# A change to a kernel

A Trainium2 kernel in raw Bass. Each change is traced through the code before it is run; then its result is given, and at the end why.

## The inputs

From the reference program:

~~~python
kernel_name = 'mk_xattn_ffn_d4_seqx_r8_3784f4'
~~~

The reference program's inputs, by name, type and shape:

~~~text
x: float32 [8, 256, 128]
ctx_1024: float32 [8, 512, 128]
fside_BxS2_0: float32 [8, 512]
mask_Bx1xSxS2_ik0: int32 [8, 1, 256, 512]
mask_BxS2_bf1: bool [8, 512]
L0_ffn_router_w: float32 [16, 128]
L0_ffn_router_b: float32 [16]
L0_ffn_w1: float32 [512, 128]
L0_ffn_b1: float32 [512]
L0_ffn_w2: float32 [128, 512]
L0_ffn_b2: float32 [128]
L1_xattn_Wv: float32 [128, 128]
L1_xattn_Wk: float32 [128, 128]
L1_xattn_Wq: float32 [128, 128]
L1_xattn_Wo: float32 [128, 128]
L1_xattn_bo: float32 [128]
L1_ffn_norm1_w: float32 [128]
L1_ffn_w1: float32 [512, 128]
L1_ffn_act_scale: float32 [1]
L1_ffn_act_bias: float32 [1]
L1_ffn_norm2_w: float32 [512]
L1_ffn_w2: float32 [128, 512]
L2_xattn_Wq: float32 [1024, 128]
L2_xattn_Wkv: float32 [2048, 128]
L2_xattn_Wout: float32 [128, 1024]
L2_xattn_b_out: float32 [128]
L2_ffn_wqkv: float32 [2, 128, 1536]
L2_ffn_q_scale: float32 [2, 64]
L2_ffn_k_scale: float32 [2, 64]
L2_ffn_wo: float32 [2, 512, 128]
L2_ffn_ln_g: float32 [2, 128]
L2_ffn_ln_b: float32 [2, 128]
L2_ffn_w1: float32 [2, 128, 682]
L2_ffn_b1: float32 [2, 682]
L2_ffn_w2: float32 [2, 341, 128]
L2_ffn_b2: float32 [2, 128]
L3_xattn_wq: float32 [128, 128]
L3_xattn_bq: float32 [128]
L3_xattn_wk: float32 [128, 128]
L3_xattn_bk: float32 [128]
L3_xattn_wv: float32 [128, 128]
L3_xattn_bv: float32 [128]
L3_xattn_wo: float32 [128, 128]
L3_xattn_bo: float32 [128]
L3_ffn_clip_x: float32 [1]
L3_ffn_clip_down: float32 [1]
L3_ffn_w_gate: float32 [352, 128]
L3_ffn_w_up: float32 [352, 128]
L3_ffn_w_down: float32 [128, 352]
~~~

## The kernel

This version passes the check below. Parts that the changes do not touch are left out, as marked.

~~~python
import numpy as np
import concourse.bass as bass
from concourse import mybir
from contextlib import ExitStack
F32 = mybir.dt.float32
BF16 = mybir.dt.bfloat16
I32 = mybir.dt.int32
U8 = mybir.dt.uint8
ACT = mybir.ActivationFunctionType
ALU = mybir.AluOpType
AX = mybir.AxisListType
P = 128
B = 8
D = 128
S = 256
# ... lines 16 to 27 left out
        self.before = 0
# ... lines 29 to 59 left out
class Machine:
    def __init__(self, nc, ctx, dram):
# ... lines 62 to 160 left out
        self.step = sig("step")
        self.act_step = sig("act_step")
# ... lines 163 to 165 left out
        self.consts = {}
def sbuf(m, ctx, name, shape, dt=F32):
    return ctx.enter_context(m.nc.sbuf_tensor(name, shape, dt))
def psum(m, ctx, name, shape, dt=F32):
    return ctx.enter_context(m.nc.psum_tensor(name, shape, dt))
# ... lines 171 to 175 left out
def load_constants(m, ctx):
    nc, d = m.nc, m.dram
    widths = dict(CONSTS)
    c = sbuf(m, ctx, "consts", [P, sum(widths.values())])
    m.consts_bf = sbuf(m, ctx, "consts_bf", [P, sum(widths[n] for n in CONSTS_BF)], BF16)
    at = at_bf = 0
    for name, w in CONSTS:
        m.consts[name] = c[:, at:at + w]
        if name == CONSTS_BF[0]:
            m.consts_source = c[:, at:at + m.consts_bf.shape[1]]
        if name in CONSTS_BF:
            m.consts[name + "_bf"] = m.consts_bf[:, at_bf:at_bf + w]
            at_bf += w
        at += w
    with nc.Block() as block:
        @block.sync
        def _(sp):
            sp.dma_start(m.x, d["x"].rearrange("(t p) d -> p t d", p=P)).then_inc(m.loaded.sem, 16)
            sp.dma_start(c[:, 0:FIRST_CONSTS], d["consts"][:, 0:FIRST_CONSTS]).then_inc(m.loaded.sem, 16)
            sp.dma_start(c[:, FIRST_CONSTS:], d["consts"][:, FIRST_CONSTS:]).then_inc(m.tables_loaded.sem, 16)
# ... lines 196 to 212 left out
class Norm:
# ... lines 214 to 243 left out
    def pool(self, pool, b):
        m, half = self.m, self.tiles // 2
        for w in range(2):
            pool.wait_ge(*m.var_eps.after(2 * b + w + 1))
            pool.tensor_tensor(self.rs[:, w * half:w * half + half], self.ve[:, w * half:w * half + half],
                               m.consts["minus_half"][:, 0:half], ALU.pow).then_inc(m.row_rstd.sem, 1)
# ... lines 250 to 253 left out
def l0_cross_attention(m):
    nc, d, x, k = m.nc, m.dram, m.x, m.consts
    with ExitStack() as ctx:
        sb = lambda name, shape, dt=F32: sbuf(m, ctx, f"{name}_l0x", shape, dt)
# ... lines 258 to 270 left out
        y_ps = [psum(m, ctx, f"y_ps{u}_l0x", [P, TPB * D]) for u in range(2)]
        with nc.Block() as block:
# ... lines 273 to 284 left out
                pool.memset(xnT[:, B * S:], 0.0).then_inc(m.zeroed.sem, 1)
                norm.pool(pool, 0)
            @block.vector
            def _(dve):
                norm.vector(dve, 0, 0, lambda j: x[:, j, :])
                def find_max(b, u, j):
                    dve.wait_ge(*m.scores_ready.after(TPB * b + j + 1))
                    dve.tensor_reduce(nmax[:, u, j:j + 1], s_ps[j][:], AX.X, ALU.max, negate=True).then_inc(m.max_ready.sem, 1)
                for j in range(TPB):
                    find_max(0, 0, j)
                with dve.Fori(0, PAIRS) as i:
                    for u in range(2):
                        b = 2 * i + u
                        for j in range(TPB):
                            dve.wait_ge(*m.turned.after(TPB * b + j + 1))
                            dve.tensor_copy(pT[j][:].rearrange("p c t -> p (c t)"), t_ps[j][:]).then_inc(m.turned_copied.sem, 1)
                            find_max(b + 1, 1 - u, j)
                        dve.wait_ge(*m.probs_ready.after(TPB * b + TPB))
                        dve.reciprocal(inv[:, u, :], sums[:, u, :]).then_inc(m.sums_inverted.sem, 1)
                        dve.wait_ge(*m.sums_inverted.after(b + 1))
                        dve.wait_ge(*m.pv_done.after(b + 1))
                        for j in range(TPB):
                            ins = dve.scalar_tensor_tensor(out=x[:, TPB * b + j, :], in0=y_ps[u][:, j * D:(j + 1) * D],
                                                           scalar=inv[:, u, j:j + 1], in1=x[:, TPB * b + j, :],
                                                           op0=ALU.mult, op1=ALU.add)
                        ins.then_inc(m.pv_copied.sem, 1)
                dve.wait_ge(*m.pv_copied.after(B))
            @block.scalar
            def _(act):
                turn_all(m, None, act, ring, first, None, xnT)
                def exponential(b, u, j):
                    act.wait_ge(*m.max_ready.after(TPB * b + j + 1))
                    act.activation(probs[j][:], s_ps[j][:], ACT.Exp, bias=nmax[:, u, j:j + 1],
                                   accum_out=sums[:, u, j:j + 1]).then_inc(m.probs_ready.sem, 1)
                act.wait_ge(*m.zeroed.after(1))
                for f in range(TURNS):
                    act.wait_ge(*ring.empty(*first(f)))
                for b in range(2):
                    act.activation(xs[b][:], xnT[:, b * S:(b + 1) * S], ACT.Copy).then_inc(m.h_moved.sem, 1)
                for j in range(TPB):
                    exponential(0, 0, j)
                with act.Fori(0, PAIRS) as i:
                    for u in range(2):
                        b = 2 * i + u
                        act.activation(xs[u][:], xnT[:, bass.ds((b + 2) * S, S)], ACT.Copy).then_inc(m.h_moved.sem, 1)
                        for j in range(TPB):
                            exponential(b + 1, 1 - u, j)
            @block.tensor
            def _(pe):
                turn_all(m, pe, None, ring, first, norm.xn[0], None)
                def scores(i, u, j):
                    b = 2 * i + u
                    if j == 0:
                        pe.wait_ge(*m.h_moved.after(b + 1))
                    pe.matmul(s_ps[j][:], xs[u][:, j * P:(j + 1) * P], ctxT[:, bass.ds(b * KV, KV)], start=True, stop=True)\
                        .then_inc(m.scores_ready.sem, 1)
                pe.wait_ge(*m.streamed[0].after(32))
                for j in range(TPB):
                    scores(0, 0, j)
                with pe.Fori(0, PAIRS) as i:
                    for u in range(2):
                        b = 2 * i + u
                        pe.wait_ge(*m.streamed[1 - u].after(32 * (i + u + 1)))
                        for j in range(TPB):
                            pe.wait_ge(*m.probs_ready.after(TPB * b + j + 1))
                            pe.wait_ge(*m.turned_copied.after(TPB * b + j - 1))
                            for c in range(CPB):
                                ins = pe.transpose(t_ps[j][:, c * P:(c + 1) * P], probs[j][:, c * P:(c + 1) * P], k["ident"])
                            ins.then_inc(m.turned.sem, 1)
                            scores(i + u, 1 - u, j)
                        pe.wait_ge(*m.pv_copied.after(b - 1))
                        for j in range(TPB):
                            pe.wait_ge(*m.turned_copied.after(TPB * b + j + 1))
                            for c in range(CPB):
                                ins = pe.matmul(y_ps[u][:, j * D:(j + 1) * D], pT[j][:, c, :], rows[:, bass.ds(CPB * b + c, 1), :],
                                                start=(c == 0), stop=(c == CPB - 1))
                        ins.then_inc(m.pv_done.sem, 1)
        norm.close(1)
        ring.close()
        for s, n in ((m.streamed[0], 32 * (PAIRS + 1)), (m.streamed[1], 32 * PAIRS), (m.zeroed, 1), (m.h_moved, B + 2),
# ... lines 365 to 370 stand in the diff
        if pe is not None:
            pe.wait_ge(*m.normed.after(4 * f + 4))
            pe.wait_ge(*ring.free(*at))
            for j in range(4):
                ins = pe.transpose(ring.bank(*at[1:])[:, j * P:(j + 1) * P], src[:, 4 * f + j, :], m.consts["ident"])
            ins.then_inc(ring.fills(*at[1:]), 1)
        if act is not None:
            act.wait_ge(*ring.full(*at))
            act.activation(dst[:, f * 512:(f + 1) * 512], ring.bank(*at[1:])[:], ACT.Copy).then_inc(ring.drains(*at[1:]), 1)
def l0_block_ffn(m):
    nc, d, x, k = m.nc, m.dram, m.x, m.consts
    pairs = m.first_pairs = FirstPairs(m)
    m.first_bits = FirstBits(m, pairs)
    keys = m.first_keys = FirstKeys(m, "l1x", biased=False)
    keys.takes(d["L1_xattn_Wk"])
    NB, TOP, HC = 16, 4, 4
    LOW, CHOSEN = -3.0e38, 3.0e38
    T, BT = B * S, 512
    STEPS, TS = T // BT, BT // P
    with ExitStack() as ctx:
        sb = lambda name, shape, dt=F32: sbuf(m, ctx, f"{name}_l0f", shape, dt)
        norm = Norm(m, ctx, NT, "l0f", buffers=1)
        router, router_b = sb("router", [P, NB]), sb("router_b", [P, NB])
        w1, b1 = sb("w1", [P, HC * P]), sb("b1", [P, HC])
        w2, b2 = sb("w2", [P, HC, D]), sb("b2", [P, 1])
        xnT = sb("xnT", [P, T])
        logits = sb("logits", [P, NT, NB + TOP])
        top = sb("top", [P, NT, 8])
        marked = sb("marked", [P, NT, NB + TOP])
        chosen, chosenT = sb("chosen", [P, NT, NB], BF16), sb("chosenT", [P, T], BF16)
        hT = sb("hT", [P, HC, T])
        yT = [sb(f"yT{u}", [P, BT]) for u in range(2)]
        TURNS = NT // 4
        LOGIT, HID = TURNS, 0
        CHOICE = STEPS * HC
        SPREAD = CHOICE + 2
        ring = Ring([psum(m, ctx, f"ring{n}_l0f", [P, BT]) for n in range(4)], m.filled, m.drained, HC // 2, lead=TURNS + 1)
        first = lambda f: (0, 0, f - ring.lead)
        yT_ps = [psum(m, ctx, f"yT_ps{u}_l0f", [P, BT]) for u in range(2)]
        y_ps = [psum(m, ctx, f"y_ps{u}_l0f", [P, BT]) for u in range(2)]
        assert STEPS == PAIRS
        with nc.Block() as block:
            @block.sync
            def _(sp):
                for dst, src in ((router[:], d["L0_ffn_router_w"]), (router_b[:], d["L0_ffn_router_b"][0].partition_broadcast(P)), (w1[:], d["L0_ffn_w1"]),
                                 (b2[:], d["L0_ffn_b2"].rearrange("o (p n) -> (o p) n", n=1)),
                                 (w2[:], d["L0_ffn_w2"].rearrange("(c p) d -> p c d", p=P))):
                    sp.dma_start(dst, src).then_inc(m.loaded.sem, 16)
                for c in range(HC):
                    sp.dma_start(b1[:, c:c + 1], d["L0_ffn_b1"][0, c * P:(c + 1) * P].rearrange("(p o) -> p o", o=1))\
                        .then_inc(m.loaded.sem, 16)
                keys.load(sp)
                keys.move(sp)
                sp.wait_ge(*m.loaded.after(16 * (5 + HC)))
            @block.gpsimd
            def _(pool):
                pool.memset(chosenT[:], 0.0).then_inc(m.zeroed.sem, 1)
                norm.pool(pool, 0)
                keys.gpsimd(pool)
            @block.vector
            def _(dve):
                norm.vector(dve, 0, 0, lambda j: x[:, j, :])
                dve.memset(logits[:, :, NB:], LOW).then_inc(m.step.sem, 1)
                at = first(LOGIT)
                dve.wait_ge(*ring.full(*at))
                dve.wait_ge(*m.loaded.after(16 * (5 + HC)))
                dve.tensor_tensor(logits[:, :, 0:NB], ring.bank(*at[1:])[:, 0:NT * NB].rearrange("p (t n) -> p t n", n=NB),
                                  router_b[:].unsqueeze(1).to_broadcast([P, NT, NB]), ALU.add)\
                    .then_inc(ring.drains(*at[1:]), 1)
                dve.wait_ge(*m.step.after(1))
                dve.wait_ge(*ring.empty(*at))
                dve.sem_inc(m.passed.sem, 1)
                for j in range(NT):
                    dve.max(top[:, j, :], logits[:, j, 0:NB]).then_inc(m.step.sem, 1)
                dve.wait_ge(*m.step.after(NT + 1))
                dve.tensor_copy(top[:, :, TOP:], logits[:, :, NB:]).then_inc(m.step.sem, 1)
                dve.wait_ge(*m.step.after(NT + 2))
                dve.sem_inc(m.passed.sem, 1)
                for j in range(NT):
                    dve.match_replace(marked[:, j, :], top[:, j, :], logits[:, j, :], CHOSEN).then_inc(m.step.sem, 1)
                dve.wait_ge(*m.step.after(2 * NT + 2))
                dve.tensor_scalar(chosen[:], marked[:, :, 0:NB], CHOSEN, None, ALU.is_equal).then_inc(m.mask_ready.sem, 1)
                for c in range(HC):
                    dve.wait_ge(*ring.empty(STEPS - 1, 0, HID + c))
                with dve.Fori(0, STEPS) as i:
                    for c in range(HC):
                        cols = hT[:, c, bass.ds(i * BT, BT)]
                        dve.wait_ge(*ring.full(i, 0, SPREAD + c))
                        dve.tensor_tensor(cols, ring.bank(0, SPREAD + c)[:], cols, ALU.mult).then_inc(ring.drains(0, SPREAD + c), 1)
                with dve.Fori(0, STEPS // 2) as i:
                    for u in range(2):
                        dve.wait_ge(*m.turned.after(2 * i + u + 1))
                        tiles = x[:, bass.ds(TS * (2 * i + u), TS), :]
                        dve.tensor_tensor(tiles, y_ps[u][:].rearrange("p (t d) -> p t d", d=D), tiles, ALU.add)\
                            .then_inc(m.x_updated.sem, 1)
                dve.wait_ge(*m.x_updated.after(STEPS))
            @block.scalar
            def _(act):
                turn_all(m, None, act, ring, first, None, xnT)
                keys.scalar(act, [t[:] for t in y_ps])
                act.wait_ge(*m.loaded.after(16 * (5 + HC)))
                with act.Fori(0, STEPS) as i:
                    for c in range(HC):
                        act.wait_ge(*ring.full(i, 0, HID + c))
                        act.activation(hT[:, c, bass.ds(i * BT, BT)], ring.bank(0, HID + c)[:], ACT.Relu, bias=b1[:, c:c + 1])\
                            .then_inc(ring.drains(0, HID + c), 1)
                act.wait_ge(*m.zeroed.after(1))
                for w in range(2):
                    act.wait_ge(*ring.full(0, 0, CHOICE + w))
                    act.activation(chosenT[0:NB, w * T // 2:(w + 1) * T // 2], ring.bank(0, CHOICE + w)[0:NB, :].bitcast(BF16), ACT.Copy)\
                        .then_inc(ring.drains(0, CHOICE + w), 1)
                with act.Fori(0, STEPS // 2) as i:
                    for u in range(2):
                        act.wait_ge(*m.pv_done.after(2 * i + u + 1))
# ... lines 485 to 490 stand in the diff
                at = first(LOGIT)
                pe.wait_ge(*ring.free(*at))
                for f in range(TURNS):
                    pe.wait_ge(*ring.empty(*first(f)))
                for j in range(NT):
                    out = ring.bank(*at[1:])[:, j * NB:(j + 1) * NB]
                    ins = pe.matmul(out, xnT[:, j * P:(j + 1) * P], router[:], start=True, stop=True)
                ins.then_inc(ring.fills(*at[1:]), 1)
                with pe.Fori(0, STEPS) as i:
                    for c in range(HC):
                        pe.wait_ge(*ring.free(i, 0, HID + c))
                        pe.matmul(ring.bank(0, HID + c)[:], w1[:, c * P:(c + 1) * P], xnT[:, bass.ds(i * BT, BT)], start=True, stop=True)\
                            .then_inc(ring.fills(0, HID + c), 1)
                pe.wait_ge(*m.mask_ready.after(1))
                for w in range(2):
                    at = (0, 0, CHOICE + w)
                    pe.wait_ge(*ring.free(*at))
                    bank = ring.bank(*at[1:])[:].bitcast(BF16)
                    for j in range(NT // 2):
                        ins = pe.transpose(bank[0:NB, j * P:(j + 1) * P], chosen[:, w * NT // 2 + j, :], k["ident_bf"])
                    ins.then_inc(ring.fills(*at[1:]), 1)
                for w in range(2):
                    pe.wait_ge(*ring.empty(0, 0, CHOICE + w))
                with pe.Fori(0, STEPS) as i:
                    for c in range(HC):
                        pe.wait_ge(*ring.free(i, 0, SPREAD + c))
                        pe.matmul(ring.bank(0, SPREAD + c)[:], k["spread4_bf"][:, c * P:(c + 1) * P], chosenT[:, bass.ds(i * BT, BT)],
                                  start=True, stop=True).then_inc(ring.fills(0, SPREAD + c), 1)
                with pe.Fori(0, STEPS // 2) as i:
                    for u in range(2):
                        for c in range(HC):
                            pe.wait_ge(*ring.empty(2 * i + u, 0, SPREAD + c))
                        for c in range(HC):
                            ins = pe.matmul(yT_ps[u][:], w2[:, c, :], hT[:, c, bass.ds((2 * i + u) * BT, BT)], start=(c == 0),
                                            stop=(c == HC - 1))
                        ins.then_inc(m.pv_done.sem, 1)
                    for u in range(2):
                        pe.wait_ge(*m.pv_copied.after(2 * i + u + 1))
                        pe.wait_ge(*m.x_updated.after(2 * i))
                        pe.wait_ge(*m.first_keys_copied.after(2))
                        for t in range(TS):
                            ins = pe.transpose(y_ps[u][:, t * D:(t + 1) * D], yT[u][:, t * P:(t + 1) * P], k["ident"])
                        ins.then_inc(m.turned.sem, 1)
        keys.close()
        norm.close(1)
        ring.close(2 + STEPS * HC)
        for s, n in ((m.loaded, 16 * (5 + HC)), (m.step, 2 * NT + 2), (m.zeroed, 1), (m.mask_ready, 1), (m.pv_done, STEPS), (m.pv_copied, STEPS),
                     (m.turned, STEPS), (m.x_updated, STEPS)):
            s.before += n
def split_parts(eng, step, at, src, dst, left, nothing, done):
    eng.tensor_tensor(dst(0), src, nothing, ALU.add).then_inc(step.sem, 1)
    eng.wait_ge(*step.after(at + 1))
    eng.tensor_tensor(left, src, dst(0), ALU.subtract).then_inc(step.sem, 1)
    eng.wait_ge(*step.after(at + 2))
    eng.tensor_tensor(dst(1), left, nothing, ALU.add).then_inc(step.sem, 1)
    eng.wait_ge(*step.after(at + 3))
    eng.tensor_tensor(dst(2), left, dst(1), ALU.subtract).then_inc(done.sem, 1)
class FirstKeys:
    STACK = [(0, 0, 0), (8, 0, 1), (16, 1, 0), (24, 1, 1), (32, 0, 2), (40, 2, 0)]
    def __init__(self, m, tag, biased):
        self.held = ExitStack()
        sb = lambda name, shape, dt=F32: sbuf(m, self.held, f"{name}_{tag}_first", shape, dt)
        self.m = m
        self.wk, self.bk, self.ctxT = sb("wk", [P, P]), sb("bk", [P, 1]), sb("ctxT", [P, 2 * KV])
        self.k_all, self.rest, self.zero = sb("k_all", [P, 2, KV]), sb("rest", [P, KV + S]), sb("zero", [P, KV])
        self.parts, self.parts_b1 = sb("parts", [P, 3, KV + S], BF16), sb("parts_b1", [P, 3, KV], BF16)
        self.split_of = [self.parts, self.parts_b1]
        self.kT = [sb(f"kT{b}", [P, HEADS // 2, KV], BF16) for b in range(2)]
        if biased:
            self.kb, self.kb_rest, self.kb_parts = sb("kb", [B, KV]), sb("kb_rest", [B, KV]), sb("kb_parts", [B, 3, KV], BF16)
            self.kb_rows = sb("kb_rows", [3 * B, KV], BF16)
        self.ones = sb("ones", [3, KV], BF16)
    def takes(self, wk, bk=None, key_bias=None):
        self.w, self.b, self.key_bias = wk, bk, key_bias
        self.loads = 32 + (16 if bk is not None else 0)
        self.moves = 16 * (2 * len(self.STACK) + (4 if key_bias is not None else 2))
        self.ones_row = 51 if key_bias is not None else 48
        m = self.m
        self.split = [m.first_keys_split.after(b + 1) for b in range(2)]
        self.all_split = self.split[1]
# ... lines 571 to 641 left out
def pair_attention(m, tag, wq, wk, wv, wo, bo, bq=None, bk=None, bv=None, mask=None, mask_t=None, key_bias=None, follow=None):
    nc, d, x, k = m.nc, m.dram, m.x, m.consts
    HD, PP = D // HEADS, HEADS // 2
    T = B * PP
# ... lines 646 to 672 left out
    with ExitStack() as ctx:
        sb = lambda name, shape, dt=F32: sbuf(m, ctx, f"{name}_{tag}", shape, dt)
# ... lines 675 to 729 left out
        with nc.Block() as block:
# ... lines 731 to 1043 left out
            def _(pe):
                def fill(job, b, half):
# ... lines 1046 to 1065 left out
                    if job == MX:
                        pe.wait_ge(*m.max_split.after(2 * b + half + 1))
                        for j in range(TPB):
                            ins = pe.matmul(misc[0:24, j * P:(j + 1) * P], mparts[:, j].rearrange("p w r n -> p (w r n)"), k["ident_bf"],
# ... lines 1070 to 1082 left out
                def mask_scores(t, j):
# ... lines 1084 to 1088 left out
                    for w in range(2):
                        pe.matmul(st_ps[j][:, w, :], k["ident_bf"], maskT_b[b % 2][:, 2 * j:2 * j + 2, :].rearrange("p c t -> p (c t)"),
# ... lines 1091 to 1173 left out
class FirstPairs:
    def __init__(self, m):
        self.held = ExitStack()
        sb = lambda name, shape, dt=F32: sbuf(m, self.held, f"{name}_l2x_first", shape, dt)
# ... lines 1178 to 1180 left out
    def extend(self):
        sb = lambda name, shape, dt=F32: sbuf(self.m, self.held, f"{name}_l2x_first", shape, dt)
# ... lines 1183 to 1204 left out
class FirstBits:
# ... lines 1206 to 1226 left out
    def power(self, pool, b):
        m, cols = self.m, slice(TPB * b, TPB * (b + 1))
        pool.wait_ge(*m.out_eps.after(b + 1))
        pool.tensor_tensor(self.rs[:, cols], self.ve[:, cols], m.consts["minus_half"][:, 0:TPB], ALU.pow).then_inc(m.out_rstd.sem, 1)
    def square_power(self, pool, b):
        m, cols = self.m, slice(TPB * b, TPB * (b + 1))
        pool.wait_ge(*m.bits_squares.after(b + 1))
        pool.tensor_tensor(self.rr[:, cols], self.ms[:, cols], m.consts["minus_half"][:, 0:TPB], ALU.pow).then_inc(m.bits_powers.sem, 1)
# ... lines 1235 to 1295 left out
class FirstLocal:
    SHIFT, TURN, QK, V = 0, 1, 2, 2 + 2 * TPB
    JOBS = V + TPB
    def __init__(self, m, pairs):
        NH, HD = 8, 64
        self.held = ExitStack()
        sb = lambda name, shape, dt=F32: sbuf(m, self.held, f"{name}_l2a_first", shape, dt)
# ... lines 1303 to 1320 left out
    def fill(self, pe, n, out, empty):
        m, k = self.m, self.m.consts
# ... lines 1323 to 1350 left out
    def power(self, pool, j):
        m, cols = self.m, slice(j * 2 * self.NH, (j + 1) * 2 * self.NH)
        pool.wait_ge(*m.local_squares_ready.after(j + 1))
        pool.tensor_tensor(self.rn[:, cols], self.ssc[:, cols], m.consts["minus_half"][:, 0:2 * self.NH], ALU.pow).then_inc(m.local_powers.sem, 1)
    def tables(self, dve):
        m, k, HD = self.m, self.m.consts, self.HD
# ... lines 1357 to 1398 left out
def wide_attention(m):
    nc, d, x, k = m.nc, m.dram, m.x, m.consts
# ... lines 1401 to 1423 left out
    before = [(XT, 0, 0), (Q, 0, 0)]
# ... lines 1425 to 1429 left out
    with ExitStack() as ctx:
        sb = lambda name, shape, dt=F32: sbuf(m, ctx, f"{name}_l2x", shape, dt)
# ... lines 1432 to 1449 left out
        inv_rest, nothing = sb("inv_rest", [P, TPB * HEADS]), sb("nothing", [P, TPB * HEADS])
# ... lines 1451 to 1459 left out
        bank = lambda job: ring[number[job] % RING]
# ... lines 1461 to 1473 left out
        with nc.Block() as block:
# ... lines 1475 to 1680 left out
            def _(pe):
                def fill(job):
# ... lines 1683 to 1728 left out
                    if f == SUMS:
                        for j in range(TPB):
                            ins = pe.matmul(out[0:3 * HEADS, j * P:(j + 1) * P], inv_parts[:, j].rearrange("p r h -> p (r h)"), k["ident_bf"],
# ... lines 1732 to 1795 left out
class FirstQuant:
    I, QMAX = 352, 127.0
    ROWS = [min(P, 352 - c * P) for c in range(-(-352 // P))]
    NC, LAST = len(ROWS), ROWS[-1]
    def __init__(self, m):
        local, NC, I = m.local, self.NC, self.I
# ... lines 1802 to 1809 left out
        def cut(*shape):
            size = int(np.prod(shape))
            piece = m.first_pairs.wq[:, at[0]:at[0] + size]
            at[0] += size
            return piece if len(shape) == 1 else piece.rearrange("p (a b) -> p a b", b=shape[-1])
# ... lines 1815 to 1827 left out
        m, x, step = self.m, self.m.x, self.m.quant_step
# ... lines 1829 to 1850 left out
    def weights(self, dve, part):
        m, w, wd, NC, LAST, QMAX = self.m, self.w, self.wd, self.NC, self.LAST, self.QMAX
        wscale, dscale = self.wscale, self.dscale
        rows = lambda n, c: w[0:self.ROWS[c], n, c, :]
        step = m.quant_step
# ... lines 1856 to 1890 left out
        if part == 7 + 2 * NC:
            dve.tensor_scalar(self.diag, m.consts["ident"], dscale, None, ALU.mult).then_inc(m.quant_ready.sem, 1)
    def power(self, pool, b):
        m, cols = self.m, slice(TPB * b, TPB * (b + 1))
        pool.wait_ge(*m.out_eps.after(b + 1))
        pool.tensor_tensor(self.rs[:, cols], self.ve[:, cols], m.consts["minus_half"][:, 0:TPB], ALU.pow).then_inc(m.out_rstd.sem, 1)
# ... lines 1897 to 1899 left out
        m, NC = self.m, self.NC
# ... lines 1901 to 1908 left out
def l1_bit_ffn(m):
    nc, d, x, k = m.nc, m.dram, m.x, m.consts
# ... lines 1911 to 1913 left out
    TS = NT // STEPS
# ... lines 1915 to 1917 left out
    with ExitStack() as ctx:
        sb = lambda name, shape, dt=F32: sbuf(m, ctx, f"{name}_l1f", shape, dt)
# ... lines 1920 to 1931 left out
        y_ps = psum(m, ctx, "y_ps_l1f", [P, TS * D])
# ... lines 1933 to 1941 left out
        with nc.Block() as block:
# ... lines 1943 to 1961 left out
            def _(dve):
# ... lines 1963 to 1989 left out
                def add_output(i):
                    dve.wait_ge(*m.pv_done.after(i + 1))
                    dve.wait_ge(*m.scales_ready.after(2 + i + 1))
                    for j in range(TS):
                        t = TS * i + j
                        ins = dve.scalar_tensor_tensor(out=x[:, t, :], in0=y_ps[:, j * D:(j + 1) * D], scalar=cc[:, t:t + 1], in1=x[:, t, :],
# ... lines 1996 to 2082 left out
            def _(pe):
                def turn_inputs(f):
# ... lines 2085 to 2087 left out
                    for j in range(TS):
                        ins = pe.transpose(t_ps[f % 2][:].bitcast(BF16)[:, j * P:(j + 1) * P], bits.xq[:, TS * f + j, :], k["ident_bf"])
# ... lines 2090 to 2106 left out
                def turn_hidden(i):
                    pe.wait_ge(*m.hidden_quantised.after(i + 1))
                    for u in range(2):
                        pe.wait_ge(*m.turned_copied.after(2 * i + u + 3))
                        for j in range(2):
                            for c in range(HC):
                                ins = pe.transpose(t_ps[u][:].bitcast(BF16)[:, (j * HC + c) * P:(j * HC + c + 1) * P],
                                                   hq[:, TS * i + 2 * u + j, c * P:(c + 1) * P], k["ident_bf"])
                        ins.then_inc(m.turned.sem, 1)
                def output(i):
                    if i:
                        pe.wait_ge(*m.x_updated.after(i))
                    for u in range(2):
                        pe.wait_ge(*m.turned_copied.after(4 + 2 * i + u + 1))
                        for j in range(2):
                            t = 2 * u + j
                            for c in range(HC):
                                ins = pe.matmul(y_ps[:, t * D:(t + 1) * D], hqT[:, TS * i + t, c * P:(c + 1) * P],
# ... lines 2125 to 2158 left out
def shift_tokens(m, pe, dve, act, ring, first, hb):
    x, k = m.x, m.consts
# ... lines 2161 to 2165 left out
        bank = ring.bank(*at[1:])[:].rearrange("p (t e) -> p t e", e=half)
# ... lines 2167 to 2174 left out
def local_attention(m, layer):
    nc, d, x, k = m.nc, m.dram, m.x, m.consts
# ... lines 2177 to 2202 left out
    with ExitStack() as ctx:
        sb = lambda name, shape, dt=F32: sbuf(m, ctx, f"{name}_l2a{layer}", shape, dt)
# ... lines 2205 to 2215 left out
        inv, inv_rest, nothing = [sb(n, [P, TPB * NH]) for n in ("inv", "inv_rest", "nothing")]
# ... lines 2217 to 2242 left out
        with nc.Block() as block:
# ... lines 2244 to 2466 left out
            def _(pe):
                def fill(i, u, f, at, prepares=None, unused=False):
# ... lines 2469 to 2494 left out
                    elif f == SUMS:
                        pe.wait_ge(*m.inv_split.after(b + 1))
                        pe.wait_ge(*ring.free(*at))
                        for j in range(TPB):
                            ins = pe.matmul(bank[0:3 * HEADS, j * P:(j + 1) * P], inv_parts[:, j].rearrange("p r h -> p (r h)"), k["ident_bf"],
# ... lines 2500 to 2592 left out
def gelu_ffn(m, layer, total=None):
    nc, d, x, k = m.nc, m.dram, m.x, m.consts
# ... lines 2595 to 2600 left out
    NC = len(ROWS)
    T, BT = B * S, 512
    NB, TB = T // BT, BT // P
    RING = 4
    half = D // 2
    with ExitStack() as ctx:
        sb = lambda name, shape, dt=F32: sbuf(m, ctx, f"{name}_l2f{layer}", shape, dt)
# ... lines 2608 to 2617 left out
        gate = sb("gate", [P, NC, BT])
        prod = sb("prod", [P, NC, T])
        ring = [psum(m, ctx, f"ring{n}_l2f{layer}", [P, BT]) for n in range(RING)]
        turn_ps = [psum(m, ctx, f"turn_ps{u}_l2f{layer}", [P, BT]) for u in range(2)]
        y_ps = [psum(m, ctx, f"y_ps{u}_l2f{layer}", [P, BT]) for u in range(2)]
# ... lines 2623 to 2631 left out
        bank = lambda n: ring[n % RING]
# ... lines 2633 to 2638 left out
        cols = lambda i: slice(BT * i, BT * (i + 1))
        with nc.Block() as block:
# ... lines 2641 to 2668 left out
            def _(dve):
# ... lines 2670 to 2693 left out
                def add_output(i):
                    dve.wait_ge(*m.bias_added.after(i + 1))
                    dve.wait_ge(*m.pv_done.after(i + 1))
                    dve.tensor_tensor(x[:, tiles(i), :], y_ps[i % 2][:].rearrange("p (t d) -> p t d", d=D), x[:, tiles(i), :], ALU.add)\
# ... lines 2698 to 2736 left out
            def _(act):
# ... lines 2738 to 2760 left out
                for i in range(NB):
# ... lines 2762 to 2769 left out
                    if keys and i == 0:
                        keys.scalar(act, [t[:] for t in y_ps])
            @block.tensor
            def _(pe):
# ... lines 2774 to 2788 left out
                def output(i):
# ... lines 2790 to 2797 left out
                    for t in range(TB):
                        for c, r in enumerate(ROWS):
                            ins = pe.matmul(y_ps[i % 2][:, t * D:(t + 1) * D], prod[0:r, c, (TB * i + t) * P:(TB * i + t + 1) * P], w2[0:r, c, :],
# ... lines 2801 to 2815 left out
                for i in range(NB):
# ... lines 2817 to 2824 left out
                    if keys and i == 0:
                        keys.tensor(pe, [t[:] for t in y_ps])
# ... lines 2827 to 2848 left out
def l3_quantised_ffn(m):
    nc, d, x, k = m.nc, m.dram, m.x, m.consts
    quant = m.first_quant
    I, ROWS, NC, LAST, QMAX = quant.I, quant.ROWS, quant.NC, quant.LAST, quant.QMAX
    T, BT = B * S, 512
    NB, TB = T // BT, BT // P
    with ExitStack() as ctx:
        sb = lambda name, shape, dt=F32: sbuf(m, ctx, f"{name}_l3f", shape, dt)
# ... lines 2857 to 2863 left out
        gate = [sb(f"gate{c}", [P, BT]) for c in range(NC)]
        hT, hq = sb("hT", [P, NB, NC, BT]), sb("hq", [P, NB, NC, BT], BF16)
        part = [sb(f"part{u}", [P, TB, D]) for u in range(2)]
        g_ps = [psum(m, ctx, f"g_ps{c}_l3f", [P, BT]) for c in range(NC)]
        u_ps = [psum(m, ctx, f"u_ps{c}_l3f", [P, BT]) for c in range(NC)]
        y_ps = [psum(m, ctx, f"y_ps{u}_l3f", [P, BT]) for u in range(2)]
        w_bank, wd_bank, d_bank, max_banks = g_ps[0], g_ps[1], g_ps[2], (y_ps[1], y_ps[0])
        SCALED = 10
        with nc.Block() as block:
# ... lines 2873 to 2881 left out
            def _(dve):
# ... lines 2883 to 2902 left out
                def hidden(n):
                    for c, r in enumerate(ROWS):
                        dve.wait_ge(*m.gate_ready.after(NC * n + c + 1))
                        dve.scalar_tensor_tensor(out=hT[0:r, n, c, :], in0=u_ps[c][0:r, :], scalar=hscale[0:r, 1, c:c + 1],
# ... lines 2907 to 2916 left out
                def add_output(n):
# ... lines 2918 to 2921 left out
                    dve.tensor_tensor(part[u][:], y_ps[u][:].rearrange("p (t d) -> p t d", d=D),
# ... lines 2923 to 2926 left out
                find_scale(0, quant.peaks, 0)
                dve.tensor_scalar(hscale[:], wscale, scale[:, 0:1], None, ALU.mult).then_inc(m.scales_ready.sem, 1)
                quantise(0)
                quantise(1)
                dve.wait_ge(*m.scales_ready.after(1))
                dve.wait_ge(*m.zeroed.after(1))
                for n in range(NB):
                    hidden(n)
                    if n + 2 < NB:
                        quantise(n + 2)
                    block_peak(n)
                dve.wait_ge(*m.hidden_clipped.after(NB))
                find_scale(1, tops[:], SCALED)
                dve.tensor_scalar(dB[:], d_bank[:, 0:D], scale[:, 1:2], None, ALU.mult).then_inc(m.step.sem, 1)
                for n in range(NB - 1):
                    round_hidden(n)
                dve.wait_ge(*m.step.after(SCALED + 3))
                add_output(0)
                round_hidden(NB - 1)
                for n in range(1, NB):
                    add_output(n)
                dve.wait_ge(*m.x_updated.after(NB))
            @block.scalar
            def _(act):
                act.activation(sig[:], quant.clips, ACT.Sigmoid).then_inc(m.act_step.sem, 1)
                act.activation(hT[LAST:P, :, NC - 1, :], k["ones"][LAST:P, 0:1].unsqueeze(1).to_broadcast([P - LAST, NB, BT]), ACT.Copy, scale=0.0)\
                    .then_inc(m.zeroed.sem, 1)
                act.wait_ge(*m.turned.after(1))
                act.activation(wT[:].rearrange("p n i -> p (n i)"), w_bank[:, 0:I].bitcast(BF16), ACT.Copy)\
                    .then_inc(m.turned_copied.sem, 1)
                act.wait_ge(*m.turned.after(2))
                low = (NC - 1) * D
                act.activation(wdT[:, 0:NC - 1, :].rearrange("p c d -> p (c d)"), wd_bank[:, 0:low // 2].bitcast(BF16), ACT.Copy)\
                    .then_inc(m.turned_copied.sem, 1)
                act.activation(wdT[0:LAST, NC - 1, :], wd_bank[0:LAST, low // 2:(low + D) // 2].bitcast(BF16), ACT.Copy)\
                    .then_inc(m.turned_copied.sem, 1)
                act.activation(warm[:], quant.clips, ACT.Silu).then_inc(m.act_step.sem, 1)
                def copy_turned(n):
                    act.wait_ge(*m.x_turned.after(n + 1))
                    act.activation(xqT[:, n * BT:(n + 1) * BT], y_ps[n % 2][:, 0:BT // 2].bitcast(BF16), ACT.Copy)\
                        .then_inc(m.turned_copied.sem, 1)
                copy_turned(0)
                copy_turned(1)
                act.wait_ge(*m.scales_ready.after(1))
                for n in range(NB):
                    for c, r in enumerate(ROWS):
                        act.wait_ge(*m.scores_ready.after(NC * n + c + 1))
                        if n:
                            act.wait_ge(*m.hidden_ready.after(NC * (n - 1) + c + 1))
                        act.activation(gate[c][0:r, :], g_ps[c][0:r, :], ACT.Silu, scale=hscale[0:r, 0, c:c + 1])\
                            .then_inc(m.gate_ready.sem, 1)
                    if n + 2 < NB:
                        copy_turned(n + 2)
                for n in range(NB):
                    act.wait_ge(*m.hidden_rounded.after(n + 1))
                    act.activation(hq[:, n].rearrange("p c t -> p (c t)"), hT[:, n].rearrange("p c t -> p (c t)"), ACT.Copy, bias=-MAGIC)\
                        .then_inc(m.hidden_quantised.sem, 1)
            @block.tensor
            def _(pe):
                bank = w_bank[:, 0:I].bitcast(BF16)
                for n in range(2):
                    for c, r in enumerate(ROWS):
                        ins = pe.transpose(bank[:, n * I + c * P:n * I + c * P + r], quant.wq[0:r, n, c, :], k["ident_bf"][0:r, 0:r])
                ins.then_inc(m.turned.sem, 1)
                bank = wd_bank[:, 0:NC * D // 2].bitcast(BF16)
                for c, r in enumerate(ROWS):
                    ins = pe.transpose(bank[0:r, c * D:(c + 1) * D], quant.wdq[:, c * P:c * P + r], k["ident_bf"])
                ins.then_inc(m.turned.sem, 1)
                def spread_max(n):
                    pe.wait_ge(*m.row_max.after(n + 1))
                    pe.transpose(max_banks[n][0:1, 0:P], top[:, n:n + 1], k["ident"]).then_inc(m.max_turned.sem, 1)
                    pe.wait_ge(*m.max_found.after(n + 1))
                    pe.matmul(max_banks[n][:, P:P + 1], k["ones"][0:1, :], peak[0:1, n:n + 1], start=True, stop=True)\
                        .then_inc(m.max_spread.sem, 1)
                def turn(n):
                    pe.wait_ge(*m.x_quantised.after(n + 1))
                    if n >= 2:
                        pe.wait_ge(*m.turned_copied.after(3 + n - 1))
                    bank = y_ps[n % 2][:, 0:BT // 2].bitcast(BF16)
                    for j in range(TB):
# ... lines 3007 to 3012 stand in the diff
                    pe.wait_ge(*m.turned_copied.after(3 + n + 1))
                    for c, r in enumerate(ROWS):
                        if n:
                            pe.wait_ge(*m.hidden_ready.after(NC * (n - 1) + c + 1))
                        cols = slice(n * BT, (n + 1) * BT)
                        pe.matmul(g_ps[c][0:r, :], wT[:, 0, c * P:c * P + r], xqT[:, cols], start=True, stop=True)
# ... lines 3019 to 3029 stand in the diff
                    if n >= 2:
                        pe.wait_ge(*m.pv_copied.after(n - 1))
                    for t in range(TB):
                        for c, r in enumerate(ROWS):
                            ins = pe.matmul(y_ps[u][:, t * D:(t + 1) * D], hq[0:r, n, c, t * P:(t + 1) * P],
                                            wdT[0:r, c, :], start=(c == 0), stop=(c == NC - 1))
                    ins.then_inc(m.pv_done.sem, 1)
        for s, n in ((m.loaded, 16 * NB), (m.step, SCALED + 3), (m.act_step, 2), (m.zeroed, 1), (m.turned, 2), (m.turned_copied, 3 + NB),
                     (m.row_max, 2), (m.max_turned, 2), (m.max_found, 2), (m.max_spread, 2), (m.x_quantised, NB),
                     (m.x_turned, NB), (m.scales_ready, 1), (m.scores_ready, NC * NB), (m.gate_ready, NC * NB), (m.hidden_ready, NC * NB),
                     (m.hidden_clipped, 2 * NB), (m.hidden_rounded, NB), (m.hidden_quantised, NB), (m.pv_done, NB), (m.pv_copied, NB),
                     (m.x_updated, NB)):
            s.before += n
    m.local.held.close()
    m.first_pairs.held.close()
PHASES = [l0_cross_attention, convert_constants, l0_block_ffn, l1_cross_attention, l1_bit_ffn, wide_attention,
          l2_local_transformer, l3_cross_attention, l3_quantised_ffn]
def program(nc, dram, out):
    with ExitStack() as ctx:
        m = Machine(nc, ctx, dram)
        load_constants(m, ctx)
        m.out = out
        for phase in PHASES:
            phase(m)
def shape_constants():
    f = np.float32
    c = {}
    c["ident"] = np.eye(P, dtype=f)
    c["ones"] = np.ones((P, P), f)
    c["shift"] = np.eye(P, k=1, dtype=f)
    last = np.zeros((P, P), f)
    last[P - 1, 0] = 1
    c["last"] = last
    for name, per in (("spread4", 4), ("spread2", 2)):
        groups = HEADS // per
        s = np.zeros((P, groups, P), f)
        for g in range(groups):
            for r in range(P):
                for part in range(3):
                    s[HEADS * part + per * g + r // (P // per), g, r] = 1
        c[name] = s.reshape(P, groups * P)
    c["minus_half"] = np.full((P, 64), -0.5, f)
    half = np.arange(0, 64, 2, dtype=f)
    inv_freq = (f(1.0) / f(10000.0) ** (half / f(64))).astype(f)
    t = np.arange(S, dtype=f)
    freqs = (t[:, None] * inv_freq[None, :]).astype(f)
    freqs = np.concatenate([freqs, freqs], -1)
    base = ((half + f(0.4 * 64)) / f(1.4 * 64)).astype(f)
    power = ((t - S // 2) / f(32)).astype(f)
    scale = (base[None, :] ** power[:, None]).astype(f)
    scale = np.concatenate([scale, scale], -1)
    sign = np.concatenate([-np.ones(32, f), np.ones(32, f)])
    tables = {"rot_qa": 8 * np.cos(freqs) * scale, "rot_qb": 8 * np.sin(freqs) * scale * sign,
              "rot_ka": np.cos(freqs) / scale, "rot_kb": np.sin(freqs) / scale * sign}
    for name, v in tables.items():
        c[name] = v.astype(f).reshape(TPB, P, 64).transpose(1, 0, 2).reshape(P, TPB * 64)
    i = np.arange(P)[:, None]
    band = []
    for q0, k0, n in ((0, 0, P), (P, 0, 2 * P)):
        q, j = q0 + i, k0 + np.arange(n)[None, :]
        band.append(np.where((q < j) | (q > j + 64), -1e30, 0.0))
    c["band"] = np.concatenate(band, 1)
    return np.concatenate([c[n] for n, _ in CONSTS], 1).astype(f)
def lay_out(inputs):
    i = {n: np.asarray(v) for n, v in inputs.items()}
    a = {}
    a["x"] = i["x"].reshape(B * S, D)
    ctx = np.concatenate([i["ctx_1024"], np.zeros((AHEAD, KV, D), np.float32)]).reshape(-1, D)
    a["ctx"] = ctx
    a["ctxT"] = ctx.T
    a["mask"] = i["mask_Bx1xSxS2_ik0"].reshape(-1, KV)
    a["mask_t"] = i["mask_Bx1xSxS2_ik0"][:, 0].transpose(0, 2, 1).reshape(-1, S)
    a["key_mask"] = i["mask_BxS2_bf1"].view(np.uint8).reshape(1, B * KV)
    a["time_bias"] = i["fside_BxS2_0"]
    by_parity = np.arange(D).reshape(HEADS // 2, 2, D // HEADS).transpose(1, 2, 0).reshape(-1)
    for n, v in i.items():
        if n[0] != "L":
            continue
        if n in ("L0_ffn_router_w", "L0_ffn_w1", "L0_ffn_w2", "L1_xattn_Wv", "L1_xattn_Wk", "L1_xattn_Wq", "L1_xattn_Wo",
                 "L1_ffn_w1", "L1_ffn_w2", "L2_xattn_Wq", "L2_xattn_Wout"):
# ... lines 3110 to 3118 left out
    a["consts"] = shape_constants()
    return {n: np.ascontiguousarray(v) for n, v in a.items()}
def kernel(**inputs):
# ... lines 3122 to 3125 left out
    dram = {n: nc.dram_tensor(f"in_{n}", v.shape, mybir.dt.from_np(v.dtype), kind="ExternalInput").ap()
# ... lines 3127 to 3131 left out
~~~

## The check

Each version is built for the chip and then run in the instruction-level simulator with its race detector on. The run must end, and the outputs must be finite and agree with the reference within bounds. A version can fail by a data race, a semaphore race, a deadlock, NaN or inf, wrong values, a read of memory that it has not written, or a refusal by the build. The simulator fills memory that was never written with NaN and refuses most reads of bytes that still belong to an earlier tile. The race detector takes semaphore waits and drains, with what follows from them, as order. Queue order serves between TensorE's matmuls and transposes, except in the row-tile case below; on another engine it does not order a compute instruction's write after an earlier compute instruction's read, whatever the distance. It also counts as data races, when nothing orders them, two engines on one PSUM bank and 32-partition quadrant, reads included; two matmuls from different row tiles of one tiling mode into one bank and quadrant; and two Pool instructions in which different Q7 cores both read or both write the same 16 partitions, the cores being counted from each operand's start partition. A wait on an engine's compute instruction covers its earlier compute instructions. Most reads of SBUF or PSUM bytes last written under another tensor's name are refused, padding included.

## Change 1, to the kernel above

~~~diff
--- before.py
+++ after.py
@@ -365,6 +365,10 @@
                      (m.scores_ready, NT + TPB), (m.max_ready, NT + TPB), (m.probs_ready, NT + TPB), (m.turned, NT),
                      (m.turned_copied, NT), (m.sums_inverted, B), (m.pv_done, B), (m.pv_copied, B)):
             s.before += n
+def stay_awake(m, pe, out, n):
+    k = m.consts
+    for i in range(n):
+        pe.matmul(out, k["ident_bf"], k["spread4_bf"][:, 0:out.shape[1]], start=(i == 0), stop=(i == n - 1))
 def turn_all(m, pe, act, ring, first, src, dst, at0=0):
     for f in range(NT // 4):
         at = first(at0 + f)
@@ -485,6 +489,7 @@
                         act.activation(yT[u][:], yT_ps[u][:], ACT.Identity, bias=b2[:, 0:1]).then_inc(m.pv_copied.sem, 1)
             @block.tensor
             def _(pe):
+                stay_awake(m, pe, y_ps[1][:], 11)
                 turn_all(m, pe, None, ring, first, norm.xn[0], None)
                 keys.tensor(pe, [t[:] for t in y_ps])
                 pe.wait_ge(*m.loaded.after(16 * (5 + HC)))
@@ -3007,6 +3012,7 @@
                         ins = pe.transpose(bank[:, j * P:(j + 1) * P], xq[:, TB * n + j, :], k["ident_bf"])
                     ins.then_inc(m.x_turned.sem, 1)
                 spread_max(0)
+                stay_awake(m, pe, u_ps[NC - 1][:], 4)
                 turn(0)
                 turn(1)
                 for n in range(NB):
@@ -3019,11 +3025,15 @@
                         pe.matmul(u_ps[c][0:r, :], wT[:, 1, c * P:c * P + r], xqT[:, cols], start=True, stop=True)\
                             .then_inc(m.scores_ready.sem, 1)
                     if n + 2 < NB:
+                        stay_awake(m, pe, y_ps[n % 2][:, BT // 2:BT], 12)
                         turn(n + 2)
+                stay_awake(m, pe, y_ps[0][:, BT // 2:BT], 14)
                 pe.wait_ge(*m.hidden_ready.after(NC * NB))
                 pe.matmul(d_bank[:, 0:D], k["ones"], quant.diag, start=True, stop=True)
                 pe.wait_ge(*m.turned_copied.after(3 + NB))
+                stay_awake(m, pe, y_ps[1][:, BT // 2:BT], 10)
                 spread_max(1)
+                stay_awake(m, pe, y_ps[1][:, BT // 2:BT], 20)
                 for n in range(NB):
                     u = n % 2
                     pe.wait_ge(*m.hidden_quantised.after(n + 1))
~~~

### Trace

1. The hunks in order.
 - New helper `stay_awake`: n bf16 matmuls of `ident_bf` by `spread4_bf[:, 0:out.shape[1]]` into `out`, one start/stop group, no semaphore.
 - `l0_block_ffn`, PE start: 11 into `y_ps[1]`, 512 columns.
 - `l3_quantised_ffn`: 4 into `u_ps[NC-1]` after `spread_max(0)`.
 - In the n loop: 12 into `y_ps[n % 2][:, 256:512]` before `turn(n + 2)`. After the loop: 14 into `y_ps[0][:, 256:512]`.
 - Around `spread_max(1)`: 10 and then 20 into `y_ps[1][:, 256:512]`.

2. Operand legality. Both operands are BF16 SBUF, K=128 and M=128, with fp32 PSUM output of at most 512 columns, one 2 KiB bank. Is `spread4_bf` 512 wide? Its existing use is `[:, c * P:(c + 1) * P]` for c to HC-1=3, and its `HEADS // 4` groups cover the 16 blocks in four chunks. The width is 512, so both the 512 and the 256 slices match the output.

3. Are the constants written before the first added PE instruction? The old first printed PE use of `ident_bf` in this phase follows `mask_ready`; the new use comes at the start of the block. The writer is in `convert_constants`, an earlier phase in `PHASES`, whose body is left out. Does a block end order it? In `l0_cross_attention` ACT produces NT+TPB `probs_ready`, but the largest printed wait is PE's `TPB * b + j + 1` at b=7, that is NT. The last `exponential` calls read `s_ps` and write `probs` with no later printed wait, yet those memories are released at phase end and reused. That passes the race check only if a phase boundary orders completion. On that inference the constants are ready. The deciding lines are not printed, so a small doubt remains.

4. `y_ps[1]` in `l0_block_ffn`. Ring 4, `yT_ps` 2 and `y_ps` 2 make eight banks, so no other live tensor shares it. The next users are `keys.tensor` (PE, later in program order) and `keys.scalar` (ACT), whose bodies are left out. In the printed part, DVE reads `y_ps[u]` after `m.turned`, and PE increments that much later. The Trainium skill's TensorE page states that matmuls start and complete in program order, so any wait on a later PE increment covers these 11. Could they leave a stale accumulation? The printed `y_ps` writes are transposes that overwrite. A group in `keys` that starts with a start flag clears the bits as well. No semaphore count changes.

5. `u_ps[2]`, with NC=3. The setup transposes use `g_ps[0]` and `g_ps[1]`; the scale search uses `max_banks[0] = y_ps[1]`. While DVE may be reading `y_ps[1]` after `max_spread`, the four new matmuls are in another bank. The first reader of `u_ps[2]` is `hidden(0)`, after `gate_ready`, which follows ACT's `scores_ready` wait. That score matmul is later on PE with `start=True`, so no dummy sum survives in the rows read, 0:96.

6. Loop, n=0. PE has already passed `turned_copied.after(3 + n + 1)`, 4: three weight copies and `copy_turned(0)`. ACT's read of `y_ps[0]` is finished before the 12 dummies. At n=1 the wait is 5, so `copy_turned(1)` has released `y_ps[1]`. ACT's next copy, from `y_ps[0]`, is another bank. DVE's first scale read of `y_ps[1]` precedes `quantise(1)`; `turn(1)` had waited `x_quantised.after(2)`, which covers it. At n=2 and 3 the branch is not taken.

7. After the loop. Does the 14-matmul group hit `copy_turned(2)` in `y_ps[0]`? PE waited for count 6 at n=2, and 7 at n=3. Both remaining copies are finished. The next reader, `find_scale(1)`, needs `spread_max(1)`, which PE has not issued. The group is clear of both.

8. Around `spread_max(1)`. The first 10 write `y_ps[1]`, released by count 7. `spread_max(1)` uses `max_banks[1] = y_ps[0]`. The final 20 run while DVE may be reading that maximum; is the bank shared? `(y_ps[1], y_ps[0])[1]` is `y_ps[0]`, whereas the dummies are in `y_ps[1]`. No conflict.

9. Output. At n=0 PE writes `y_ps[0]` after `hidden_quantised.after(1)`, which follows DVE's `round_hidden(0)`, issued after `find_scale(1)`. At n=1 the real matmul for each column tile has `start=(c == 0)`, so dummy values are overwritten. At n=2 and 3 `pv_copied.after(1)` and `(2)` release the banks as before.

10. Row tiles: every added matmul spans all 128 rows. The neighbouring K=1 matmul in `spread_max` starts at row zero, in a different tiling mode, so the stated cross-row-tile clash does not arise.

11. Weighing: no fault found. The riskiest access is the final group of 20 beside DVE's maximum read, closed by `max_banks` naming `y_ps[0]` for index 1. The residual risk is the unprinted constant conversion. The forecast is a pass.

Verdict before the run: it passes the check (chance of passing: 91 in 100).

### Result

The version passed the check. It also gave the right result on a Trainium2 chip.

## Why change 1 passed

A near version failed with a data race:

~~~text
PsumBankConflict: PSUM bank conflict (core 0): DVE READ(y_ps0_l3f) and the earlier PE WRITE(y_ps0_l3f) both use PSUM bank 6, partitions 0-31, and nothing orders them: the earlier instruction is PE instruction #7727 and engine DVE is only synchronized with PE instructions through #7707.
Prior Instruction I-22014 :  PE Matmult out=[dt.float32@y_ps0_l3f_set+256:[[512, 128], [1, 256]]] in=[dt.bfloat16@consts_bf_set+128:[[1664, 128], [1, 256]], dt.bfloat16@consts_bf_set:[[1664, 128], [1, 128]]] start_tensor_calc=False stop_tensor_calc=True tile_size=(128, 128) tile_position=(0, 0) 
[cut]
~~~

From that version to this one:

~~~diff
--- before.py
+++ after.py
@@ -3032,7 +3032,7 @@
                 pe.matmul(d_bank[:, 0:D], k["ones"], quant.diag, start=True, stop=True)
                 pe.wait_ge(*m.turned_copied.after(3 + NB))
-                stay_awake(m, pe, y_ps[0][:, BT // 2:BT], 10)
+                stay_awake(m, pe, y_ps[1][:, BT // 2:BT], 10)
                 spread_max(1)
-                stay_awake(m, pe, y_ps[0][:, BT // 2:BT], 20)
+                stay_awake(m, pe, y_ps[1][:, BT // 2:BT], 20)
                 for n in range(NB):
                     u = n % 2
~~~

The easiest place to break is the group of 20 that follows `spread_max(1)`. That call ends with a matmul into `max_banks[1]`, and `max_banks` is `(y_ps[1], y_ps[0])`, so the maximum lies in `y_ps[0]`. Its `max_spread` increment releases DVE's scale search, which reads that bank while PE runs on without a wait. The 20 matmuls carry no increment, so nothing orders them with that read. Only `stay_awake(m, pe, y_ps[1][:, BT // 2:BT], 20)` keeps them in the other bank.

The near version wrote `y_ps[0]` there. Its message names a DVE read and a PE write of `y_ps0_l3f` in bank 6. PE #7727 minus #7707 is 20: DVE is ordered through, likely, the spread matmul, and #7727 is likely the group's last matmul (256 columns, start False, stop True). The other columns do not help, since the rule goes by bank and quadrant. That rule stands in the message, the check and the Trainium skill's PSUM page.

The group of 10 precedes `spread_max(1)` on PE, so #7707 would cover it in either bank. Here it writes `y_ps[1]`, free after `pe.wait_ge(*m.turned_copied.after(3 + NB))`. The output loop reaches `y_ps[0]` only after `hidden_quantised`, which follows the scale search.

The trace in hindsight. Step 8 decided it: it indexed `max_banks[1]` to `y_ps[0]` and set the 20 dummies in `y_ps[1]` against it, the pair that the near version's message shows colliding. Step 3 rested on the left-out body of `convert_constants` and on an inference about phase ends; step 4 on the left-out `keys` bodies. The pass settles for the simulator that the constants were written in time and that those uses of `y_ps[1]` do not clash. The chip's right result is a separate run, which showed no harm.

To carry over. When semaphore-free filler matmuls are added after a matmul that releases another engine's read, and PE does not wait for that read before them, resolve the bank through any list index and check that the filler writes a different PSUM bank or other quadrants; other columns of the same bank and quadrants are not enough.
